# Pair convolution, four-direction selective scan, linear attention and feed-forward layers

A Trainium2 kernel in raw Bass, and a series of changes to it. Each change is traced through the code, then its result is given.

Each engine runs its own loop over `NB` = 4 samples, and counting semaphores from `EVENTS` with thresholds that grow with `s` order the engines. The sync engine loads `x0`, waits for `fo3`, stores `xb` and waits for that store. Within a sample, PE does the matmuls and transposes into the four PSUM tensors, while the scalar, vector and pool engines do activations, elementwise work and padding in the shared buffers `V`, `Y`, `T` and `TMP`. A runtime value `flat` selects `flat_scan` or `full_scan`, and the path taken raises the other path's counts so that later thresholds still match. Many of the waits on an engine's own earlier results go through the `Chain` counters `dve_own` and `act_own`.

## The inputs

The reference program's inputs, by name, type and shape:

~~~text
x: float32 [4, 96, 32, 32]
L0_conv_weight: float32 [96, 96, 96]
L0_conv_bias: float32 [96]
L0_conv_mask: float32 [96, 96, 96]
L1_conv_in_proj_w: float32 [384, 96]
L1_conv_conv_w: float32 [192, 1, 3, 3]
L1_conv_conv_b: float32 [192]
L1_conv_x_proj_w: float32 [4, 38, 192]
L1_conv_dt_proj_w: float32 [4, 192, 6]
L1_conv_dt_proj_b: float32 [4, 192]
L1_conv_A_log: float32 [4, 192, 16]
L1_conv_Ds: float32 [4, 192]
L1_conv_ln_g: float32 [192]
L1_conv_ln_b: float32 [192]
L1_conv_c1_w: float32 [384, 192, 1, 1]
L1_conv_c1_b: float32 [384]
L1_conv_bn1_g: float32 [384]
L1_conv_bn1_b: float32 [384]
L1_conv_bn1_m: float32 [384]
L1_conv_bn1_v: float32 [384]
L1_conv_c2_w: float32 [384, 1, 3, 3]
L1_conv_c2_b: float32 [384]
L1_conv_bn2_g: float32 [384]
L1_conv_bn2_b: float32 [384]
L1_conv_bn2_m: float32 [384]
L1_conv_bn2_v: float32 [384]
L1_conv_c3_w: float32 [96, 384, 1, 1]
L1_conv_c3_b: float32 [96]
L1_conv_se1_w: float32 [48, 96]
L1_conv_se1_b: float32 [48]
L1_conv_se2_w: float32 [96, 48]
L1_conv_se2_b: float32 [96]
L2_attn_Wqkv: float32 [96, 288]
L2_attn_bqkv: float32 [288]
L2_attn_Wff: float32 [96, 96]
L2_attn_bff: float32 [96]
L2_ffn_W1: float32 [384, 96]
L2_ffn_b1: float32 [384]
L2_ffn_W2: float32 [96, 384]
L2_ffn_b2: float32 [96]
L3_attn_Wqkv: float32 [96, 288]
L3_attn_bqkv: float32 [288]
L3_attn_Wff: float32 [96, 96]
L3_attn_bff: float32 [96]
L3_ffn_W1: float32 [384, 96]
L3_ffn_b1: float32 [384]
L3_ffn_W2: float32 [96, 384]
L3_ffn_b2: float32 [96]
~~~

## The kernel

This version passes the check below. Parts that the changes do not touch are left out, as marked.

~~~python
from contextlib import ExitStack
import numpy as np
import concourse.bass as bass
from concourse import mybir
ALU = mybir.AluOpType
ACT = mybir.ActivationFunctionType
F32 = mybir.dt.float32
I32 = mybir.dt.int32
BF16 = mybir.dt.bfloat16
F16 = mybir.dt.float16
F8 = mybir.dt.float8e5
AX = mybir.AxisListType.X
NB, C, HW = 4, 96, 32
L = HW * HW
HL = L // 2
PW = HW + 2
E, R, N, K = 192, 6, 16, 4
EB = E - 128
Q = 32
HID = 4 * C
NH, D = 6, C // 6
CH = 128
NCH = L // CH
NT = 6
GN_EPS, LN_EPS, BN_EPS, PHI_EPS = 1e-5, 1e-5, 1e-5, 1e-12
FLAT = 2.0 ** -26
OFF01 = [[(0, [Q + 4 * t + q] * Q) for q in range(4)] for t in range(8)]
OFF2 = [[(q % 2, [2 * Q + 2 * t + q // 2] * Q) for q in range(4)] for t in range(16)]
DIAG = [[[(j, [Q * j + (r + 4 * t + q) % Q for r in range(Q)]) for q in range(4)] for t in range(5)] for j in range(3)]
PAIRS = [(OFF01[t], 0, 1, t) for t in range(8)] + [(OFF2[t], 3, 2, 8 + t) for t in range(16)] \
    + [(DIAG[j][t], j, j, 24 + t) for j in range(3) for t in range(5)]
NPAIR = len(PAIRS)
NSEL = 29
REPLICA = [[0, 0, 0, 0], [1, 1, 1, 1], [2, 2, 2, 2], [0, 1, 0, 1]]
def pair_index():
    c = np.zeros((128, NPAIR), np.int64)
    d = np.zeros((128, NPAIR), np.int64)
    seen = set()
    use = np.zeros((128, NPAIR), bool)
    for t, (rows, _, _, _) in enumerate(PAIRS):
        for q, (blk, ds) in enumerate(rows):
            for r in range(Q):
                a, b = Q * blk + r, ds[r]
                c[Q * q + r, t], d[Q * q + r, t] = a, b
                key = (min(a, b), max(a, b))
                if key not in seen:
                    seen.add(key)
                    use[Q * q + r, t] = True
    assert len(seen) == C * (C + 1) // 2
    return c, d, use
COLS = {}
NCOL = 0
# ... lines 53 to 59 left out
WEIGHTS = [
    ("cols", (128, NCOL), F32), ("pair_w", (128, NPAIR * C), F32), ("pair_m", (128, NPAIR * C), F32),
    ("pair_wt", (128, NPAIR * C), F32), ("pair_mt", (128, NPAIR * C), F32),
    ("w_in", (C, 448), F32), ("w_xp", (128, 512), F32), ("w_dt", (128, E), F32),
    ("w_c1", (128, 2 * 384), F32), ("w_c3", (128, 3 * C), F32), ("w_se1", (C, 48), F32), ("w_se2", (48, C), F32),
    ("w_qkv2", (C, 3 * C), F32), ("w_ff2", (C, C), F32), ("b_kv2", (1, 2 * 2 * C), F32),
    ("w_1_2", (C, HID), F32), ("w_2_2", (128, 3 * C), F32),
    ("w_qkv3", (C, 3 * C), F32), ("w_ff3", (C, C), F32), ("b_kv3", (1, 2 * 2 * C), F32),
    ("w_1_3", (C, HID), F32), ("w_2_3", (128, 3 * C), F32),
]
CONSTS = [
    ("k_sel", (C, NSEL * 128), BF16), ("k_rep", (C, 4 * 128), F32), ("k_grp", (C, C), F32), ("k_one", (128, 128), F32),
    ("k_id", (128, 128), F32), ("k_tri", (128, 128), F32), ("k_fold", (128, 64), F32), ("k_head", (C, C), F32),
    ("k_use", (128, 2 * NPAIR), F32),
]
EVENTS = """setup_w setup_dma pair_dma x_in out_dma setup pair_sym pad_zero
 g0_sum g0_mean g0_nm g0_sq g0_var g0_ve g0_rs g0_xn g1_sum g1_mean g1_nm g1_sq g1_var g1_ve g1_rs g1_xn
 pooled rep_mm rep_hi rep_sb rep_split pair_bc pair_pp pair_mm l0_out
 inproj xi_pad z_sb conv xi_sig xi_done xs_pool xs_act proj proj_act proj_dve
 dt_mm dt_x dt_nabs dt_u dt_w dt_t dt_t2 dt_pool dt_v dt_sum dec_max dec_tr flag
 f_tr f_vt f_g f_gm f_h f_hs f_y f_yo path_dve
 s_sel s_bc s_act s_step s_pre s_out setup_act c_rows
 comb fold ys lm_mean lm_xc lm_sq lm_var lm_rs lm_u c1_mm c1_act c2_dve c2_act c3_mm t3 se1 se1_r se2 se2_e l1_out
 a2_mean a2_xc a2_sq a2_var a2_rs a2_xn kv2 q2 kvs2 vk2 vkm2 m12 m1s2 att2 ao2
 b2_mean b2_xc b2_sq b2_var b2_rs b2_xn up2 up16_2 up8_2 dn2 dn16_2 fo2
 a3_mean a3_xc a3_sq a3_var a3_rs a3_xn kv3 q3 kvs3 vk3 vkm3 m13 m1s3 att3 ao3
 b3_mean b3_xc b3_sq b3_var b3_rs b3_xn up3 up16_3 up8_3 dn3 dn16_3 fo3
 dve_own act_own pool_own""".split()
ACT_OWN, DVE_OWN = 20, 108
SETUP = 16 * (len([n for n, _, _ in WEIGHTS if not n.startswith("pair")]) + len(CONSTS))
def hybrid_kernel(nc, x_dram, out_dram, w, k):
    with ExitStack() as ctx:
        def sb(name, shape, dt=F32):
            return ctx.enter_context(nc.sbuf_tensor(name, shape, dt))
        ev = {n: ctx.enter_context(nc.semaphore(n)) for n in EVENTS}
        pa = ctx.enter_context(nc.psum_tensor("pa", [128, L], F32))
        pb = ctx.enter_context(nc.psum_tensor("pb", [128, L], F32))
        pc = ctx.enter_context(nc.psum_tensor("pc", [128, L], F32))
        px = ctx.enter_context(nc.psum_tensor("px", [128, L], F32))
        ps3 = [pa, pb, pc]
        W = {n: sb(n, [shape[0], shape[1]]) for n, shape, _ in WEIGHTS
             if not n.startswith("pair") and not n.startswith("w_1_") and not n.startswith("w_2_")
             and not n.startswith("b_kv")}
        KC = {n: sb(n, [shape[0], shape[1]], dt) for n, shape, dt in CONSTS}
# ... lines 104 to 123 left out
        V = sb("V", [128, NT * L])
        Y = sb("Y", [128, NT * L])
        T = sb("T", [128, 2 * L])
        TMP = sb("TMP", [128, 9 * L])
        def wait_alone(engine, sem, value):
            with engine.register() as reg:
                engine.reg_mov(reg, value)
                engine.wait_ge(ev["setup"], 1)
                engine.wait_ge(sem, reg)
        def row(buf, i, rows=128):
            return buf[0:rows, i * L:(i + 1) * L]
        def col(name, i=0, rows=128, base=0):
            o = COLS[name] + i
            return cols[base:base + rows, o:o + 1]
        def img(ap):
            return ap.rearrange("p (h w) -> p h w", w=HW)
        def c_dir(d, c):
            return TMP[:, (5 + d) * L + c * CH:(5 + d) * L + (c + 1) * CH]
        def flip_img(ap):
            return ap.rearrange("p (w h) -> p h w", h=HW)
        D_S1, D_B1, D_S2, D_B2, D_DSA, D_DSB, D_NSE2, D_B1Q, D_B2Q, D_EPS, D_SIG, D_AMAX = 0, 3, 6, 9, 12, 13, 14, 15, 21, 23, 24, 25
        D_ONE = 31
        D_TMP = 32
        def dcol(i, rows=128):
            return derived[0:rows, i:i + 1]
# ... lines 149 to 154 left out
        h16 = [row(Y, m).bitcast(F16)[:, 0:L] for m in range(3)]
        hb = [row(V, 3 + m).bitcast(F16)[:, 0:L] for m in range(3)]
        h8 = [row(Y, 3 + m).bitcast(F8)[:, 0:L] for m in range(3)]
        y16, yb16 = row(V, 0, C).bitcast(F16)[:, 0:L], row(Y, 0, C).bitcast(F16)[:, 0:L]
        block = ctx.enter_context(nc.Block())
        @block.sync
        def _(sp):
            for n in W:
                sp.dma_start(W[n][:, :], w[n][:, :]).then_inc(ev["setup_w"], 16)
            for n, _, _ in CONSTS:
                sp.dma_start(KC[n][:, :], k[n][:, :]).then_inc(ev["setup_w"], 16)
            for i in (2, 3):
                sp.dma_start(bkv[i][:, :], w[f"b_kv{i}"].broadcast_to([128, 4 * C])).then_inc(ev["setup_w"], 16)
                sp.dma_start(xa[:, (i - 2) * HID:(i - 1) * HID], w[f"w_1_{i}"][:, :]).then_inc(ev["setup_w"], 16)
                sp.dma_start(row(z, 0)[:, (i - 2) * 3 * C:(i - 1) * 3 * C], w[f"w_2_{i}"][:, :]).then_inc(ev["setup_w"], 16)
            n = NPAIR * C
            for dst, name in ((wsym[:, :], "pair_w"), (V[:, 0:n], "pair_m"), (Y[:, 0:n], "pair_wt"), (TMP[:, 0:n], "pair_mt")):
                sp.dma_start(dst, w[name][:, :]).then_inc(ev["pair_dma"], 16)
            with sp.Fori(0, NB) as s:
                sp.wait_ge(ev["l0_out"], s * 2)
                sp.dma_start(x0[:, :], x_dram[bass.ds(s, 1), :, :].rearrange("a c l -> (a c) l")).then_inc(ev["x_in"], 16)
                sp.wait_ge(ev["fo3"], s + 1)
                sp.dma_start(out_dram[bass.ds(s, 1), :, :].rearrange("a c l -> (a c) l"), xb[:, :]).then_inc(ev["out_dma"], 16)
                wait_alone(sp, ev["out_dma"], s * 16 + 16)
        @block.tensor
        def _(pe):
            mm = nc.tensor.matmul
            def group_norm(g, s):
                pe.wait_ge(ev[g + "_sum"], s + 1)
                mm(px[0:C, 0:1], KC["k_grp"][:, :], tiny[0:C, 0:1], start=True, stop=True).then_inc(ev[g + "_mean"], 1)
                pe.wait_ge(ev[g + "_sq"], s + 1)
                mm(px[0:C, 1:2], KC["k_grp"][:, :], tiny[0:C, 2:3], start=True, stop=True).then_inc(ev[g + "_var"], 1)
            def layer_norm(g, s, x, sq, ready):
                pe.wait_ge(ev[ready], s + 1)
                for h in range(2):
                    last = mm(pa[0:C, h * HL:(h + 1) * HL], KC["k_one"][0:C, 0:C], x[:, h * HL:(h + 1) * HL], start=True, stop=True)
                last.then_inc(ev[g + "_mean"], 1)
                pe.wait_ge(ev[g + "_sq"], s + 1)
                for h in range(2):
                    last = mm(pb[0:C, h * HL:(h + 1) * HL], KC["k_one"][0:C, 0:C], sq[:, h * HL:(h + 1) * HL], start=True, stop=True)
                last.then_inc(ev[g + "_var"], 1)
            def layer0(s):
                group_norm("g0", s)
# ... lines 198 to 207 left out
                for h in range(2):
                    for t in range(NPAIR + 1):
                        n = h * NPAIR + t
                        if t < NPAIR:
                            _, _, blk, sel = PAIRS[t]
                            if t:
                                pe.wait_ge(ev["pair_pp"], s * 2 * NPAIR + n)
                            mm(px[:, HL:L], KC["k_sel"][:, sel * 128:(sel + 1) * 128],
                               split[:, blk * L + h * HL:blk * L + (h + 1) * HL], start=True, stop=True).then_inc(ev["pair_bc"], 1)
                        if t:
                            pe.wait_ge(ev["pair_pp"], s * 2 * NPAIR + n)
                            if t == 1 and h:
                                pe.wait_ge(ev["l0_out"], s * 2 + 1)
                            mm(px[0:C, 0:HL], wsym[:, (t - 1) * C:t * C], pp[:, ((n - 1) % 2) * HL:((n - 1) % 2 + 1) * HL],
                               start=(t == 1), stop=(t == NPAIR)).then_inc(ev["pair_mm"], 1)
            def layer1_in(s):
# ... lines 224 to 233 left out
                for t in range(2):
                    for h in range(2):
                        cs = slice(h * HL, (h + 1) * HL)
                        mm(ps3[t][:, cs], W["w_xp"][:, t * 128:(t + 1) * 128], xiA[:, cs], start=True, stop=False)
                        last = mm(ps3[t][:, cs], W["w_xp"][0:EB, 256 + t * 128:256 + (t + 1) * 128], xiB[:, cs],
# ... lines 239 to 242 left out
                for j in range(NT):
# ... lines 244 to 246 left out
                    for h in range(2):
                        cs = slice(h * HL, (h + 1) * HL)
                        if j < K:
                            last = mm(p[:, cs], W["w_dt"][Q * j:Q * j + Q, 0:128], T[Q * j:Q * j + Q, cs], start=True, stop=True)
# ... lines 251 to 258 left out
            def flat_scan(s):
# ... lines 260 to 262 left out
                def turn(c):
                    cs = slice(c * CH, (c + 1) * CH)
                    if c:
                        pe.wait_ge(ev["f_vt"], s * NCH + c)
                    for j in range(NT):
                        pe.transpose(pa[:, j * 128:(j + 1) * 128], V[:, j * L + c * CH:j * L + (c + 1) * CH], KC["k_id"][:, :])
                    pe.transpose(pa[:, 768:896], T[:, cs], KC["k_id"][:, :]).then_inc(ev["f_tr"], 1)
                    if c:
                        pe.wait_ge(ev["f_gm"], s * NCH + c)
                    for d in range(K):
                        last = mm(pb[:, d * 128:(d + 1) * 128], T[:, cs], c_dir(d, c), start=True, stop=True)
                    last.then_inc(ev["f_g"], 1)
                pe.wait_ge(ev["c_rows"], s * 5 + 5)
                turn(0)
                for c in range(NCH):
# ... lines 278 to 305 left out
            def full_scan(s):
                for j in range(NT):
                    with pe.Fori(0, N) as n:
                        at = s * NT * N + j * N + n
                        pe.wait_ge(ev["s_sel"], at + 1)
                        for i, p in enumerate((pa, pb)):
                            for h in range(2):
                                last = mm(p[:, h * HL:(h + 1) * HL], TMP[:, 7 * L:7 * L + 128],
                                          T[:, i * L + h * HL:i * L + (h + 1) * HL], start=True, stop=True)
                        last.then_inc(ev["s_bc"], 1)
            def layer1_out(s):
                pe.wait_ge(ev["comb"], s + 1)
# ... lines 318 to 341 left out
                for m in range(3):
                    pe.wait_ge(ev["c2_act"], s * 3 + m + 1)
                    for h in range(2):
                        last = mm(pa[0:C, h * HL:(h + 1) * HL], W["w_c3"][:, m * C:(m + 1) * C],
# ... lines 346 to 351 left out
            def attention(i, s, x, ready):
                g = f"a{i}"
                layer_norm(g, s, x, row(V, 1, C), ready)
                pe.wait_ge(ev[g + "_xn"], s + 1)
                xn, wq, kv = row(V, 2, C), W[f"w_qkv{i}"], Y[:, 0:NCH * 2 * C].rearrange("p (c n) -> p c n", c=NCH)
                for h in range(2):
                    last = mm(pc[0:C, h * HL:(h + 1) * HL], wq[:, 0:C], xn[:, h * HL:(h + 1) * HL], start=True, stop=True)
                last.then_inc(ev[f"q{i}"], 1)
                for c in range(NCH):
                    p, o = (pa, pb)[c // 4], ((c % 4) // 2) * HL + (c % 2) * 2 * C
                    last = mm(p[:, o:o + 2 * C], xn[:, c * CH:(c + 1) * CH], wq[:, C:3 * C], start=True, stop=True)
                last.then_inc(ev[f"kv{i}"], 1)
                pe.wait_ge(ev[f"kvs{i}"], s + 1)
                for c in range(NCH):
                    last = mm(pa[0:C, 0:C], kv[:, c, C:2 * C], kv[:, c, 0:C], start=(c == 0), stop=(c == NCH - 1))
                last.then_inc(ev[f"vk{i}"], 1)
                pe.wait_ge(ev[f"vkm{i}"], s + 1)
                mm(pb[0:C, 0:C], vk_sb, W[f"w_ff{i}"][:, :], start=True, stop=True).then_inc(ev[f"m1{i}"], 1)
                pe.wait_ge(ev[f"m1s{i}"], s + 1)
                for h in range(2):
                    last = mm(pc[0:C, h * HL:(h + 1) * HL], m1_sb, row(V, 3, C)[:, h * HL:(h + 1) * HL], start=True, stop=True)
                last.then_inc(ev[f"att{i}"], 1)
# ... lines 374 to 390 left out
            with pe.Fori(0, NB) as s:
# ... lines 392 to 395 left out
                with pe.If(flat):
                    flat_scan(s)
                    pe.sem_inc(ev["s_bc"], NT * N)
                with pe.Else():
                    full_scan(s)
                    for n in ("f_tr", "f_g", "f_h", "f_y"):
                        pe.sem_inc(ev[n], NCH)
                layer1_out(s)
                attention(2, s, xb[:, :], "l1_out")
# ... lines 405 to 408 left out
        def _(act):
            fn = nc.scalar.activation
            own = Chain(act, ev["act_own"], ACT_OWN, wait_alone)
            def group_norm(g, s, x, junk):
                act.wait_ge(ev[g + "_nm"], s + 1)
                fn(junk, x, ACT.Square, bias=tiny[0:C, 1:2], accum_out=tiny[0:C, 2:3]).then_inc(ev[g + "_sq"], 1)
                act.wait_ge(ev[g + "_ve"], s + 1)
                own(fn(tiny[0:C, 4:5], tiny[0:C, 3:4], ACT.Ln), s)
                fn(tiny[0:C, 4:5], tiny[0:C, 4:5], ACT.Exp, scale=-0.5).then_inc(ev[g + "_rs"], 1)
            def inverse_root(g, s, rows, var, scale):
                act.wait_ge(ev[g + "_var"], s + 1)
                own(fn(row(Y, 4, rows), var, ACT.Ln, scale=scale, bias=dcol(D_EPS, rows)), s)
                own(fn(row(Y, 4, rows), row(Y, 4, rows), ACT.Exp, scale=-0.5), s)
                fn(row(Y, 5, rows), row(Y, 4, rows), ACT.Square).then_inc(ev[g + "_rs"], 1)
            def layer_norm(g, s):
                act.wait_ge(ev[g + "_xc"], s + 1)
                fn(row(V, 1, C), row(V, 0, C), ACT.Square).then_inc(ev[g + "_sq"], 1)
                inverse_root(g, s, C, pb[0:C, :], -1.0)
            def layer0(s):
                act.wait_ge(ev["x_in"], s * 16 + 16)
                group_norm("g0", s, x0[:, :], pooled[:, :])
                for j in range(4):
                    act.wait_ge(ev["rep_mm"], s * 4 + j + 1)
                    fn(row(rep, j), px[:, :], ACT.Copy).then_inc(ev["rep_sb"], 1)
                    if j < 3:
                        act.wait_ge(ev["rep_sb"], s * 4 + j + 1)
                        fn(split[:, j * L:(j + 1) * L], rep[0:C, j * L:(j + 1) * L], ACT.Copy).then_inc(ev["rep_hi"], 1)
# ... lines 436 to 451 left out
                fn(flip_img(V[0:64, 5 * L:6 * L]), img(lo), ACT.Copy).then_inc(ev["xs_act"], 1)
                fn(flip_img(V[64:128, 5 * L:6 * L])[:, ::-1, ::-1], img(hi), ACT.Copy).then_inc(ev["xs_act"], 1)
                for d in range(K):
                    act.wait_ge(ev["proj"], s * 2 + 1)
                    to_order(fn_copy, T[Q * d:Q * d + Q, 0:L], pa[Q * d:Q * d + Q, :], d).then_inc(ev["proj_act"], 1)
                for j in range(NT):
                    act.wait_ge(ev["dt_mm"], s * NT + j + 1)
                    if j >= 2:
                        act.wait_ge(ev["dt_t2"], s * NT + j - 1)
                    fn(row(TMP, j % 2), ps3[j % 3][:, :], ACT.Identity, bias=col("dt_b", j)).then_inc(ev["dt_x"], 1)
                    act.wait_ge(ev["dt_nabs"], s * NT + j + 1)
                    own(fn(row(TMP, 2 + j % 2), row(TMP, 2 + j % 2), ACT.Exp), s)
                    fn(row(Y, j), row(TMP, 2 + j % 2), ACT.Ln, bias=one_col).then_inc(ev["dt_u"], 1)
                    if j:
                        sum_dt(j - 1, s)
                sum_dt(NT - 1, s)
            def sum_dt(j, s):
                act.wait_ge(ev["dt_pool"], s * NT + j + 1)
                act.wait_ge(ev["dt_sum"], s * NT + j)
                fn(row(TMP, 7), row(Y, j), ACT.Copy, accum_out=ssum[:, j:j + 1]).then_inc(ev["dt_sum"], 1)
            def fn_copy(out, in_):
                return fn(out, in_, ACT.Copy)
            def flat_scan(s):
                def out(c):
                    act.wait_ge(ev["f_y"], s * NCH + c + 1)
                    fn(Y[:, :].rearrange("p (j l) -> p j l", j=NT)[:, :, c * CH:(c + 1) * CH],
                       pc[:, 0:NT * CH].rearrange("p (j l) -> p j l", j=NT), ACT.Copy).then_inc(ev["f_yo"], 1)
                for c in range(NCH):
                    act.wait_ge(ev["f_tr"], s * NCH + c + 1)
                    if c >= 2:
                        act.wait_ge(ev["f_y"], s * NCH + c - 1)
                    fn(TMP[:, (c % 2) * 896:(c % 2 + 1) * 896], pa[:, 0:896], ACT.Copy).then_inc(ev["f_vt"], 1)
                    if c:
                        out(c - 1)
                out(NCH - 1)
            def full_scan(s):
                for j in range(NT):
                    with act.Fori(0, N) as n:
                        at = s * NT * N + j * N + n
                        act.wait_ge(ev["s_sel"], at + 1)
                        fn(row(TMP, 1), row(Y, j), ACT.Exp, scale=tiny[:, 12:13])
                        fn(row(TMP, 2), row(TMP, 0), ACT.Sigmoid, scale=tiny[:, 12:13], bias=dcol(D_SIG)).then_inc(ev["s_act"], 1)
            def layer1_out(s):
                act.wait_ge(ev["lm_xc"], s + 1)
# ... lines 496 to 503 left out
                for m in range(3):
                    act.wait_ge(ev["c2_dve"], s * 3 + m + 1)
                    fn(row(Y, m), row(TMP, 4 + m), ACT.Relu, scale=dcol(D_S2 + m), bias=dcol(D_B2 + m)).then_inc(ev["c2_act"], 1)
                act.wait_ge(ev["c3_mm"], s + 1)
                fn(row(V, 2, C), pa[0:C, :], ACT.Identity, bias=col("c3_b", 0, C), accum_out=tiny[0:C, 9:10]).then_inc(ev["t3"], 1)
# ... lines 509 to 512 left out
            def attention(i, s):
                layer_norm(f"a{i}", s)
                act.wait_ge(ev[f"q{i}"], s + 1)
                own(fn(row(V, 3, C), pc[0:C, :], ACT.Identity, bias=col(f"bq{i}", 0, C)), s)
                act.wait_ge(ev[f"m1{i}"], s + 1)
                fn(m1_sb, pb[0:C, 0:C], ACT.Copy).then_inc(ev[f"m1s{i}"], 1)
            def feed_forward(i, s):
                layer_norm(f"b{i}", s)
                for m in range(3):
                    act.wait_ge(ev[f"up{i}"], s * 3 + m + 1)
                    fn(h16[m], ps3[m][:, :], ACT.Copy).then_inc(ev[f"up16_{i}"], 1)
                act.wait_ge(ev[f"dn{i}"], s + 1)
                fn(y16, pa[0:C, :], ACT.Copy).then_inc(ev[f"dn16_{i}"], 1)
            one_col = dcol(D_ONE)
            act.wait_ge(ev["setup_dma"], 1)
            own.k0(fn(derived[:, D_TMP + 6:D_TMP + 12], derived[:, D_TMP:D_TMP + 6], ACT.Ln))
            fn(derived[:, D_TMP + 6:D_TMP + 12], derived[:, D_TMP + 6:D_TMP + 12], ACT.Exp, scale=-0.5).then_inc(ev["setup_act"], 1)
            act.wait_ge(ev["setup"], 1)
            with act.Fori(0, NB) as s:
# ... lines 532 to 536 left out
                with act.If(flat):
                    flat_scan(s)
                    act.sem_inc(ev["s_act"], NT * N)
                with act.Else():
                    full_scan(s)
                    for n in ("f_vt", "f_yo"):
                        act.sem_inc(ev[n], NCH)
                layer1_out(s)
                for i in (2, 3):
# ... lines 546 to 549 left out
        def _(dve):
# ... lines 551 to 553 left out
            def newton(g, s, out, first, square, value):
                own(v.tensor_tensor(square, square, value, mul), s)
                own(v.tensor_scalar(square, square, -0.5, 1.5, mul, add), s)
                own(v.tensor_tensor(out, first, square, mul), s)
# ... lines 558 to 570 left out
            def layer_norm(g, s, x, out):
                dve.wait_ge(ev[g + "_mean"], s + 1)
                v.tensor_tensor(row(V, 0, C), x, pa[0:C, :], add).then_inc(ev[g + "_xc"], 1)
                dve.wait_ge(ev[g + "_rs"], s + 1)
                sq = row(Y, 5, C)
                own(v.scalar_tensor_tensor(sq, pb[0:C, :], LN_EPS, sq, sub, mul), s)
                own(v.tensor_scalar(sq, sq, 0.5, 1.5, mul, add), s)
                own(v.tensor_tensor(sq, sq, row(Y, 4, C), mul), s, out.dtype == F8)
                if out.dtype == F8:
                    v.tensor_tensor(out, row(V, 0, C), sq, mul, saturate=False).then_inc(ev[g + "_xn"], 1)
                else:
                    v.tensor_tensor(out, row(V, 0, C), sq, mul).then_inc(ev[g + "_xn"], 1)
            def layer0(s):
# ... lines 584 to 593 left out
                for j in range(3):
# ... lines 595 to 598 left out
                    own(v.tensor_copy(sp[2 * Q:C, :], r[2 * Q:C, :]), s)
                    v.tensor_tensor(sp[2 * Q:C, :], r[2 * Q:C, :], sp[2 * Q:C, :], sub).then_inc(ev["rep_split"], 1)
                    dve.wait_ge(ev["rep_split"], s * 3 + j + 1)
                dve.wait_ge(ev["rep_sb"], s * 4 + 4)
                for h in range(2):
# ... lines 604 to 613 left out
                    v.scalar_tensor_tensor(xa[:, cs], px[0:C, 0:HL], col("bias0", 0, C), x0[:, cs], add, add) \
                        .then_inc(ev["l0_out"], 1)
                dve.wait_ge(ev["l0_out"], s * 2 + 2)
            def depthwise(s, acc, pad, w, done):
                for t in range(9):
                    src = pad[:, t // 3:t // 3 + HW, t % 3:t % 3 + HW]
                    if t == 0:
                        ins = v.tensor_scalar(img(acc), src, col(*w(t)), None, mul)
                    else:
                        ins = v.scalar_tensor_tensor(img(acc), src, col(*w(t)), img(acc), mul, add)
                    if t < 8:
                        own(ins, s)
                ins.then_inc(ev[done], 1)
            def layer1_in(s):
# ... lines 628 to 638 left out
                for j in range(NT + 1):
# ... lines 640 to 649 left out
                    if j:
# ... lines 651 to 655 left out
                        v.tensor_tensor(row(V, j - 1), row(V, j - 1), row(Y, j - 1), mul).then_inc(ev["dt_v"], 1)
                dve.wait_ge(ev["dt_sum"], s * NT + NT)
                own(v.tensor_tensor(ssum[:, 0:NT], ssum[:, 0:NT], derived[:, D_AMAX:D_AMAX + NT], mul), s)
                v.reduce_max(tiny[:, 8:9], ssum[:, 0:NT], AX).then_inc(ev["dec_max"], 1)
# ... lines 660 to 682 left out
            def full_scan(s):
                S, a, q, g, h, acc = (row(TMP, i) for i in range(6))
                ident = KC["k_id"]
                dve.wait_ge(ev["c_rows"], s * 5 + 5)
                for j in range(NT):
                    pre = (s * NT + j) * 3
                    v.memset(row(TMP, 6), 0.0).then_inc(ev["s_pre"], 1)
                    v.memset(acc, 0.0).then_inc(ev["s_pre"], 1)
                    dve.wait_ge(ev["s_pre"], pre + 2)
                    v.tensor_tensor_scan(S, row(Y, j), row(TMP, 6), 0.0, add, add).then_inc(ev["s_pre"], 1)
                    wait_alone(dve, ev["s_pre"], pre + 3)
                    with dve.Fori(0, N) as n:
                        at = s * NT * N + j * N + n
# ... lines 696 to 699 left out
                        v.tensor_scalar(tiny[:, 12:13], cols[:, bass.ds(n + (COLS["A_log"] + j * N), 1)], -1.0, None, mul) \
                            .then_inc(ev["s_sel"], 1)
                        dve.wait_ge(ev["s_act"], at + 1)
                        v.tensor_tensor(g, row(V, j), q, mul).then_inc(ev["s_step"], 1)
                        dve.wait_ge(ev["s_step"], at * 5 + 1)
                        dve.wait_ge(ev["s_bc"], at + 1)
                        v.tensor_tensor(g, g, pa[:, :], mul).then_inc(ev["s_step"], 1)
                        dve.wait_ge(ev["s_step"], at * 5 + 2)
                        v.tensor_tensor_scan(h, a, g, 0.0, mul, add).then_inc(ev["s_step"], 1)
                        dve.wait_ge(ev["s_step"], at * 5 + 3)
                        v.tensor_tensor(h, h, pb[:, :], mul).then_inc(ev["s_step"], 1)
                        dve.wait_ge(ev["s_step"], at * 5 + 4)
                        v.tensor_tensor(acc, acc, h, add).then_inc(ev["s_step"], 1)
                        dve.wait_ge(ev["s_step"], at * 5 + 5)
                    v.tensor_copy(row(Y, j), acc).then_inc(ev["s_out"], 1)
                    dve.wait_ge(ev["s_out"], s * NT + j + 1)
            def layer1_out(s):
                dve.wait_ge(ev["f_yo"], s * NCH + NCH)
                dve.wait_ge(ev["s_out"], s * NT + NT)
                y = [row(Y, j) for j in range(NT)]
                t1, t2, ysA, tB, ysB = (row(V, i) for i in range(5))
# ... lines 721 to 731 left out
                own(v.scalar_tensor_tensor(xcA, pb[:, :], C / E, ysA, mul, add), s)
                v.scalar_tensor_tensor(xcB, pb[0:EB, :], C / E, ysB[0:EB, :], mul, add).then_inc(ev["lm_xc"], 1)
                dve.wait_ge(ev["lm_rs"], s + 1)
                rs, sq = row(Y, 4), row(Y, 5)
                own(v.tensor_scalar(t1, pc[:, :], -C / E, LN_EPS, mul, add), s)
                newton("lm", s, sq, rs, sq, t1)
                own(v.scalar_tensor_tensor(xcA, xcA, col("ln_g", 0), sq, mul, mul), s)
                own(v.scalar_tensor_tensor(xcB, xcB, col("ln_g", 1, EB), sq[0:EB, :], mul, mul), s)
                dve.wait_ge(ev["z_sb"], s * 2 + 2)
                v.scalar_tensor_tensor(row(V, 0), xcA, col("ln_b", 0), row(z, 0), add, mul)
                v.scalar_tensor_tensor(row(V, 1, EB), xcB, col("ln_b", 1, EB), row(z, 1, EB), add, mul).then_inc(ev["lm_u"], 1)
                for m in range(3):
                    dve.wait_ge(ev["c1_act"], s * 3 + m + 1)
                    depthwise(s, row(TMP, 4 + m), pads2[:, m], lambda t, m=m: ("c2_w", 9 * m + t), "c2_dve")
                dve.wait_ge(ev["se2_e"], s + 1)
                own(v.tensor_scalar(tiny[0:C, 11:12], tiny[0:C, 11:12], 1.0, None, add), s)
                own(v.reciprocal(tiny[0:C, 11:12], tiny[0:C, 11:12]), s)
                own(v.tensor_scalar(tiny[0:C, 11:12], tiny[0:C, 11:12], 1.0, None, add), s)
                dve.wait_ge(ev["out_dma"], s * 16)
                v.scalar_tensor_tensor(xb[:, :], row(V, 2, C), tiny[0:C, 11:12], xa[:, :], mul, add).then_inc(ev["l1_out"], 1)
                dve.wait_ge(ev["l1_out"], s + 1)
            def attention(i, s):
                layer_norm(f"a{i}", s, xb[:, :], row(V, 2, C))
                dve.wait_ge(ev[f"kv{i}"], s + 1)
                bias = bkv[i][:, :].rearrange("p (a n) -> p a n", a=1).broadcast_to([128, 2, 4 * C])
                for h, p in enumerate((pa, pb)):
                    last = v.tensor_tensor(Y[:, h * 8 * C:(h + 1) * 8 * C].rearrange("p (b n) -> p b n", b=2),
                                           p[:, :].rearrange("p (b n) -> p b n", b=2)[:, :, 0:4 * C], bias, add)
                last.then_inc(ev[f"kvs{i}"], 1)
                dve.wait_ge(ev[f"vk{i}"], s + 1)
                v.tensor_tensor(vk_sb, pa[0:C, 0:C], KC["k_head"][:, :], mul).then_inc(ev[f"vkm{i}"], 1)
                dve.wait_ge(ev[f"att{i}"], s + 1)
                v.scalar_tensor_tensor(xa[:, :], pc[0:C, :], col(f"bff{i}", 0, C), xb[:, :], add, add).then_inc(ev[f"ao{i}"], 1)
                dve.wait_ge(ev[f"ao{i}"], s + 1)
            def feed_forward(i, s):
                layer_norm(f"b{i}", s, xa[:, :], x8)
                for m in range(3):
                    dve.wait_ge(ev[f"up16_{i}"], s * 3 + m + 1)
                    own(v.tensor_scalar(hb[m], h16[m], dcol(D_B1Q + 3 * (i - 2) + m), 0.0, add, ALU.max), s, True)
                    v.tensor_copy(h8[m], hb[m], saturate=False).then_inc(ev[f"up8_{i}"], 1)
                dve.wait_ge(ev[f"dn16_{i}"], s + 1)
                own(v.tensor_scalar(yb16, y16, dcol(D_B2Q + i - 2, C), None, add), s)
                v.tensor_tensor(xb[:, :], xa[:, :], yb16, add).then_inc(ev[f"fo{i}"], 1)
                dve.wait_ge(ev[f"fo{i}"], s + 1)
# ... lines 776 to 782 left out
            last.then_inc(ev["setup_dma"], 1)
            dve.wait_ge(ev["setup_act"], 1)
            ve, r, t = (derived[:, D_TMP + 6 * i:D_TMP + 6 * i + 6] for i in range(3))
            o(v.tensor_tensor(t, r, r, mul))
# ... lines 787 to 790 left out
                def three(n):
                    return cols[:, COLS[n]:COLS[n] + 3]
# ... lines 793 to 821 left out
            with dve.Fori(0, NB) as s:
# ... lines 823 to 827 left out
                with dve.If(flat):
                    flat_scan(s)
                    dve.sem_inc(ev["s_sel"], NT * N)
                    dve.sem_inc(ev["s_step"], NT * N * 5)
                    dve.sem_inc(ev["s_pre"], NT * 3)
                    dve.sem_inc(ev["s_out"], NT)
                with dve.Else():
                    full_scan(s)
                    for n in ("f_gm", "f_hs"):
                        dve.sem_inc(ev[n], NCH)
                layer1_out(s)
                for i in (2, 3):
                    attention(i, s)
                    feed_forward(i, s)
                own.end()
        @block.gpsimd
        def _(pool):
            g = nc.gpsimd
            pool.wait_ge(ev["setup"], 1)
            with pool.Fori(0, NB) as s:
                wait_alone(pool, ev["c2_act"], s * 3)
                g.memset(TMP[:, 0:2 * PW * PW], 0.0).then_inc(ev["pad_zero"], 1)
                wait_alone(pool, ev["xi_done"], s * 2 + 1)
                src = row(V, 0)
                g.tensor_copy(row(V, 1), src[:, ::-1]).then_inc(ev["xs_pool"], 1)
                g.tensor_copy(flip_img(row(V, 2)), img(src)).then_inc(ev["xs_pool"], 1)
                g.tensor_copy(flip_img(row(V, 3))[:, ::-1, ::-1], img(src)).then_inc(ev["xs_pool"], 1)
                for j in range(NT):
                    pool.wait_ge(ev["dt_t2"], s * NT + j + 1)
                    g.tensor_tensor(row(Y, j), row(Y, j), row(TMP, 5 + j % 2), ALU.add).then_inc(ev["dt_pool"], 1)
                wait_alone(pool, ev["dt_sum"], s * NT + NT)
                g.memset(TMP[:, 5 * L:9 * L], 0.0).then_inc(ev["c_rows"], 1)
                wait_alone(pool, ev["c_rows"], s * 5 + 1)
                for d in range(K):
                    r = slice(Q * d, Q * d + Q)
                    g.tensor_copy(TMP[r, (5 + d) * L:(6 + d) * L], T[r, L:2 * L]).then_inc(ev["c_rows"], 1)
                wait_alone(pool, ev["comb"], s + 1)
                g.memset(TMP[:, 0:PAD3], 0.0).then_inc(ev["pad_zero"], 1)
class Chain:
    def __init__(self, engine, sem, per, wait_alone):
        self.engine, self.sem, self.per, self.wait_alone, self.k, self.base = engine, sem, per, wait_alone, 0, 0
    def k0(self, ins):
        ins.then_inc(self.sem, 1)
        self.base += 1
        self.engine.wait_ge(self.sem, self.base)
    def start(self):
        self.k = 0
    def __call__(self, ins, s, alone=False):
        ins.then_inc(self.sem, 1)
        self.k += 1
        wait = self.wait_alone if alone else type(self.engine).wait_ge
        wait(self.engine, self.sem, s * self.per + (self.base + self.k))
    def end(self):
        assert self.k == self.per, (self.k, self.per)
def to_order(copy, out, src, d):
    if d == 0:
        return copy(out, src)
    if d == 1:
        return copy(out, src[:, ::-1])
    dst = out.rearrange("p (w h) -> p h w", h=HW)
    return copy(dst if d == 2 else dst[:, ::-1, ::-1], src.rearrange("p (h w) -> p h w", w=HW))
def build(nc):
    x = nc.dram_tensor("x_dram", (NB, C, L), F32, kind="ExternalInput").ap()
    w = {n: nc.dram_tensor(n + "_dram", shape, dt, kind="ExternalInput").ap() for n, shape, dt in WEIGHTS}
    k = {n: nc.dram_tensor(n + "_dram", shape, dt, kind="ExternalInput").ap() for n, shape, dt in CONSTS}
    out = nc.dram_tensor("out_dram", (NB, C, L), F32, kind="ExternalOutput").ap()
    hybrid_kernel(nc, x, out, w, k)
def constants():
    import ml_dtypes
    f = np.float32
    sel = np.zeros((C, NSEL, 128), f)
    for rows, _, _, m in PAIRS:
        for q, (_, ds) in enumerate(rows):
            for r, d in enumerate(ds):
                sel[d % Q::Q, m, Q * q + r] = 1.0
    rep = np.zeros((C, 4, 128), f)
    for m, blocks in enumerate(REPLICA):
        for q, b in enumerate(blocks):
            rep[Q * b:Q * b + Q, m, Q * q:Q * q + Q] = np.eye(Q, dtype=f)
    grp = np.arange(C) // 3
    c, d, use = pair_index()
    return {
        "k_sel": sel.reshape(C, -1).astype(ml_dtypes.bfloat16),
        "k_rep": rep.reshape(C, -1),
        "k_grp": np.where(grp[:, None] == grp[None, :], -1.0 / (3 * L), 0.0).astype(f),
        "k_one": np.full((128, 128), -1.0 / C, f),
        "k_id": np.eye(128, dtype=f),
        "k_tri": np.triu(np.ones((128, 128), f)),
        "k_fold": np.tile(np.eye(64, dtype=f), (2, 1)),
        "k_head": np.where(np.arange(C)[:, None] // D == np.arange(C)[None, :] // D, D ** -0.5, 0.0).astype(f),
        "k_use": np.concatenate([use, use & (c != d)], axis=1).astype(f),
    }
def layout(i):
    f = np.float32
    out = {}
    cols = np.zeros((128, NCOL), f)
    def put(name, a, at=0, base=0):
        a = np.asarray(a, f).reshape(a.shape[0], -1)
        o = COLS[name] + at
        cols[base:base + a.shape[0], o:o + a.shape[1]] = a
    def put_ab(name, a, n=1):
        put(name, a[:128])
        for b in (0, 64):
            put(name, a[128:], n, b)
    def put_m(name, a, n=1):
        for m in range(3):
            put(name, a[128 * m:128 * (m + 1)], n * m)
    put_ab("conv_w", i["L1_conv_conv_w"].reshape(E, 9), 9)
    put_ab("conv_b", i["L1_conv_conv_b"])
    put_ab("ln_g", i["L1_conv_ln_g"])
# ... lines 938 to 948 left out
    for c in (1, 2):
        put_m(f"c{c}_b", i[f"L1_conv_c{c}_b"])
        for t in "gbmv":
            put_m(f"bn{c}_{t}", i[f"L1_conv_bn{c}_{t}"])
    put_m("c2_w", i["L1_conv_c2_w"].reshape(2 * E, 9), 9)
    put("c3_b", i["L1_conv_c3_b"])
    put("se1_b", i["L1_conv_se1_b"])
    put("se2_b", i["L1_conv_se2_b"])
    put("bias0", i["L0_conv_bias"])
    for l in (2, 3):
# ... lines 959 to 964 left out
        out[f"b_kv{l}"] = np.tile(i[f"L{l}_attn_bqkv"][C:], 2)[None]
        out[f"w_1_{l}"] = i[f"L{l}_ffn_W1"].T
        out[f"w_2_{l}"] = i[f"L{l}_ffn_W2"].reshape(C, 3, 128).transpose(2, 1, 0).reshape(128, -1)
    out["cols"] = cols
    c, d, _ = pair_index()
    for name, a in (("w", i["L0_conv_weight"]), ("m", i["L0_conv_mask"])):
        a = a.transpose(1, 2, 0)
        out["pair_" + name] = a[c, d].reshape(128, -1)
        out["pair_" + name + "t"] = a[d, c].reshape(128, -1)
    win = i["L1_conv_in_proj_w"].T
    out["w_in"] = np.concatenate([win[:, :128], win[:, 128:E], win[:, 128:]], axis=1)
# ... lines 976 to 979 left out
    xp[:E, 1, :, 0:N] = xpw[:, R + N:].transpose(2, 0, 1)
    out["w_xp"] = np.concatenate([xp[:128].reshape(128, 256), xp[128:].reshape(128, 256)], axis=1)
    wdt = np.zeros((K, Q, E), f)
    wdt[:, N:N + R] = i["L1_conv_dt_proj_w"].transpose(0, 2, 1)
    out["w_dt"] = wdt.reshape(128, E)
    c1 = np.zeros((256, 2 * E), f)
    c1[:E] = i["L1_conv_c1_w"].reshape(2 * E, E).T
    out["w_c1"] = np.concatenate([c1[:128], c1[128:]], axis=1)
    out["w_c3"] = i["L1_conv_c3_w"].reshape(C, 3, 128).transpose(2, 1, 0).reshape(128, -1)
    out["w_se1"] = i["L1_conv_se1_w"].T
    out["w_se2"] = i["L1_conv_se2_w"].T
    return out
def kernel(**inputs):
    import concourse.bacc as bacc
    from concourse.bass_utils import run_bass_kernel_spmd
    inputs = {n: np.asarray(a) for n, a in inputs.items()}
    nc = bacc.Bacc("TRN2", target_bir_lowering=False, num_devices=1)
    build(nc)
    arrays = {"x": inputs["x"].reshape(NB, C, L), **layout(inputs), **constants()}
    arrays = {n + "_dram": np.ascontiguousarray(a) for n, a in arrays.items()}
    r = run_bass_kernel_spmd(nc, [arrays], core_ids=[0])
    return r.results[0]["out_dram"].reshape(NB, C, HW, HW)
~~~

## The check

Each version is built for the chip and then run in the instruction-level simulator with its race detector on. The run must end, and the outputs must be finite and agree with the reference within bounds. A version can fail by a data race (a PSUM bank conflict among them), a semaphore race, a deadlock, NaN or inf, wrong values, a read of memory that it has not written, or a refusal by the build. The simulator fills memory that was never written with NaN and refuses most reads of bytes that still belong to an earlier tile.

## Change 1, to the kernel above

~~~diff
--- before.py
+++ after.py
@@ -78,7 +78,7 @@
  inproj xi_pad z_sb conv xi_sig xi_done xs_pool xs_act proj proj_act proj_dve
  dt_mm dt_x dt_nabs dt_u dt_w dt_t dt_t2 dt_pool dt_v dt_sum dec_max dec_tr flag
  f_tr f_vt f_g f_gm f_h f_hs f_y f_yo path_dve
- s_sel s_bc s_act s_step s_pre s_out setup_act c_rows
+ s_sel s_bc s_act s_step s_pre s_out setup_act c_rows xb_free
  comb fold ys lm_mean lm_xc lm_sq lm_var lm_rs lm_u c1_mm c1_act c2_dve c2_act c3_mm t3 se1 se1_r se2 se2_e l1_out
  a2_mean a2_xc a2_sq a2_var a2_rs a2_xn kv2 q2 kvs2 vk2 vkm2 m12 m1s2 att2 ao2
  b2_mean b2_xc b2_sq b2_var b2_rs b2_xn up2 up16_2 up8_2 dn2 dn16_2 fo2
@@ -170,8 +170,8 @@
             n = NPAIR * C
             for dst, name in ((wsym[:, :], "pair_w"), (V[:, 0:n], "pair_m"), (Y[:, 0:n], "pair_wt"), (TMP[:, 0:n], "pair_mt")):
                 sp.dma_start(dst, w[name][:, :]).then_inc(ev["pair_dma"], 16)
+            sp.sem_inc(ev["xb_free"], 1)
             with sp.Fori(0, NB) as s:
-                sp.wait_ge(ev["l0_out"], s * 2)
                 sp.dma_start(x0[:, :], x_dram[bass.ds(s, 1), :, :].rearrange("a c l -> (a c) l")).then_inc(ev["x_in"], 16)
                 sp.wait_ge(ev["fo3"], s + 1)
                 sp.dma_start(out_dram[bass.ds(s, 1), :, :].rearrange("a c l -> (a c) l"), xb[:, :]).then_inc(ev["out_dma"], 16)
@@ -467,7 +467,8 @@
                 sum_dt(NT - 1, s)
             def sum_dt(j, s):
                 act.wait_ge(ev["dt_pool"], s * NT + j + 1)
-                act.wait_ge(ev["dt_sum"], s * NT + j)
+                if j:
+                    act.wait_ge(ev["dt_sum"], s * NT + j)
                 fn(row(TMP, 7), row(Y, j), ACT.Copy, accum_out=ssum[:, j:j + 1]).then_inc(ev["dt_sum"], 1)
             def fn_copy(out, in_):
                 return fn(out, in_, ACT.Copy)
@@ -747,7 +748,7 @@
                 own(v.tensor_scalar(tiny[0:C, 11:12], tiny[0:C, 11:12], 1.0, None, add), s)
                 own(v.reciprocal(tiny[0:C, 11:12], tiny[0:C, 11:12]), s)
                 own(v.tensor_scalar(tiny[0:C, 11:12], tiny[0:C, 11:12], 1.0, None, add), s)
-                dve.wait_ge(ev["out_dma"], s * 16)
+                dve.wait_ge(ev["xb_free"], s + 1)
                 v.scalar_tensor_tensor(xb[:, :], row(V, 2, C), tiny[0:C, 11:12], xa[:, :], mul, add).then_inc(ev["l1_out"], 1)
                 dve.wait_ge(ev["l1_out"], s + 1)
             def attention(i, s):
@@ -845,7 +846,6 @@
             g = nc.gpsimd
             pool.wait_ge(ev["setup"], 1)
             with pool.Fori(0, NB) as s:
-                wait_alone(pool, ev["c2_act"], s * 3)
                 g.memset(TMP[:, 0:2 * PW * PW], 0.0).then_inc(ev["pad_zero"], 1)
                 wait_alone(pool, ev["xi_done"], s * 2 + 1)
                 src = row(V, 0)
@@ -863,6 +863,7 @@
                     g.tensor_copy(TMP[r, (5 + d) * L:(6 + d) * L], T[r, L:2 * L]).then_inc(ev["c_rows"], 1)
                 wait_alone(pool, ev["comb"], s + 1)
                 g.memset(TMP[:, 0:PAD3], 0.0).then_inc(ev["pad_zero"], 1)
+                wait_alone(pool, ev["c2_act"], s * 3 + 3)
 class Chain:
     def __init__(self, engine, sem, per, wait_alone):
         self.engine, self.sem, self.per, self.wait_alone, self.k, self.base = engine, sem, per, wait_alone, 0, 0
~~~

The change adds a semaphore `xb_free` that replaces `out_dma` in the vector engine's wait before it writes `xb`, drops the `l0_out` wait before the `x0` load, skips the `dt_sum` wait at `j == 0`, and moves the pool's `c2_act` wait to the loop's end. Two things are to be checked: whether `x0` is reloaded only after its last read, and whether `xb_free` reaches `s + 1` in every sample.

The sync engine starts the load of `x0` for a later sample only after the previous trip's `sp.wait_ge(ev["fo3"], s + 1)` and its `out_dma` wait. The vector engine raises `fo3` at the end of `feed_forward`. Earlier in that sample its `layer0` reads `x0` and then stands at `dve.wait_ge(ev["l0_out"], s * 2 + 2)`. The scalar engine's Square of `x0` raises `g0_sq`, which PE awaits before its later matmuls. All these reads end before the reload.

`sp.sem_inc(ev["xb_free"], 1)` stands before `with sp.Fori(0, NB) as s:`, and the sync loop body holds no increment of it. The count becomes 1 and stays there. In sample 0 the vector engine needs 1 and passes.

In sample 1, `dve.wait_ge(ev["xb_free"], s + 1)` needs 2. The vector engine stops before it raises `l1_out` to 2, so PE stands at `l1_out`, the scalar engine at `a2_xc`, and the sync engine at `fo3` for 2. All three wait for the vector engine, and none can raise `xb_free`: the machine deadlocks.

Verdict: it deadlocks.

Result: the version deadlocked.

~~~text
DeadlockException: Deadlock detected!
simulate(): machine quiescent with 47 timeline(s) still parked — deadlock:
  core 0 I-1202: parked on DeviceAcquire { device: Engine { engine: PE, component: WAIT_STAGE }, role: OTHER, parts: DeviceParts { mask: 65535, mode: 0 } }
  core 0 I-1202: parked on SemWait { wait: SyncWait { sync_type: semaphore, id: 194, ant_name: Some("l1_out"), wait_mode: sem_ge_reg, wait_value: None, wait_reg: Some("PE_tmp_117") }, receive_overhead_ns: 29 }
  core 0 I-1203: parked on DeviceAcquire { device: Engine { engine: PE, component: WAIT_STAGE }, role: OTHER, parts: DeviceParts { mask: 65535, mode: 0 } }
  core 0 I-1205: parked on DeviceAcquire { device: Engine { engine: PE, component: WAIT_STAGE }, role: OTHER, parts: DeviceParts { mask: 65535, mode: 0 } }
[cut]
~~~

## Change 2, to the kernel above

~~~diff
--- before.py
+++ after.py
@@ -78,7 +78,7 @@
  inproj xi_pad z_sb conv xi_sig xi_done xs_pool xs_act proj proj_act proj_dve
  dt_mm dt_x dt_nabs dt_u dt_w dt_t dt_t2 dt_pool dt_v dt_sum dec_max dec_tr flag
  f_tr f_vt f_g f_gm f_h f_hs f_y f_yo path_dve
- s_sel s_bc s_act s_step s_pre s_out setup_act c_rows
+ s_sel s_bc s_act s_step s_pre s_out setup_act c_rows xb_free
  comb fold ys lm_mean lm_xc lm_sq lm_var lm_rs lm_u c1_mm c1_act c2_dve c2_act c3_mm t3 se1 se1_r se2 se2_e l1_out
  a2_mean a2_xc a2_sq a2_var a2_rs a2_xn kv2 q2 kvs2 vk2 vkm2 m12 m1s2 att2 ao2
  b2_mean b2_xc b2_sq b2_var b2_rs b2_xn up2 up16_2 up8_2 dn2 dn16_2 fo2
@@ -170,12 +170,13 @@
             n = NPAIR * C
             for dst, name in ((wsym[:, :], "pair_w"), (V[:, 0:n], "pair_m"), (Y[:, 0:n], "pair_wt"), (TMP[:, 0:n], "pair_mt")):
                 sp.dma_start(dst, w[name][:, :]).then_inc(ev["pair_dma"], 16)
+            sp.sem_inc(ev["xb_free"], 1)
             with sp.Fori(0, NB) as s:
-                sp.wait_ge(ev["l0_out"], s * 2)
                 sp.dma_start(x0[:, :], x_dram[bass.ds(s, 1), :, :].rearrange("a c l -> (a c) l")).then_inc(ev["x_in"], 16)
                 sp.wait_ge(ev["fo3"], s + 1)
                 sp.dma_start(out_dram[bass.ds(s, 1), :, :].rearrange("a c l -> (a c) l"), xb[:, :]).then_inc(ev["out_dma"], 16)
                 wait_alone(sp, ev["out_dma"], s * 16 + 16)
+                sp.sem_inc(ev["xb_free"], 1)
         @block.tensor
         def _(pe):
             mm = nc.tensor.matmul
@@ -747,7 +748,7 @@
                 own(v.tensor_scalar(tiny[0:C, 11:12], tiny[0:C, 11:12], 1.0, None, add), s)
                 own(v.reciprocal(tiny[0:C, 11:12], tiny[0:C, 11:12]), s)
                 own(v.tensor_scalar(tiny[0:C, 11:12], tiny[0:C, 11:12], 1.0, None, add), s)
-                dve.wait_ge(ev["out_dma"], s * 16)
+                dve.wait_ge(ev["xb_free"], s + 1)
                 v.scalar_tensor_tensor(xb[:, :], row(V, 2, C), tiny[0:C, 11:12], xa[:, :], mul, add).then_inc(ev["l1_out"], 1)
                 dve.wait_ge(ev["l1_out"], s + 1)
             def attention(i, s):
~~~

The change adds a semaphore `xb_free`, raised by the sync engine before its loop and after each `out_dma` wait, makes the vector engine wait on it before writing `xb`, and drops the `l0_out` wait before the `x0` load. Two things are to be checked: whether `xb_free` reaches `s + 1` only once the previous output DMA has read `xb`, and whether every read of `x0` precedes its next load.

`xb_free` is raised once before the sync loop and once per trip, after `wait_alone(sp, ev["out_dma"], s * 16 + 16)`. When the store of sample `s - 1` has completed, its count is 1 + `s`, exactly what `dve.wait_ge(ev["xb_free"], s + 1)` needs. One store is in flight at a time, and the Trainium skill's page "DMA: Bandwidth & Descriptors" says that the full 16 means all data has landed, so `xb` has been read. Sample 0 needs 1, which is there before any store. No count is short, and no write of `xb` comes early.

`x0` is read by the scalar engine's Square, which raises `g0_sq`, and by the vector engine's `layer0`, which ends at `dve.wait_ge(ev["l0_out"], s * 2 + 2)`. PE awaits `g0_sq` before the matmuls that raise `att2`, and the vector engine awaits `att2` before it raises `fo3`. The sync engine passes `sp.wait_ge(ev["fo3"], s + 1)` before the next trip's load. Both reads are therefore over when `x0` is overwritten.

Verdict: it passes the check.

Result: the version passed the check.

## Change 3, on top of change 2

~~~diff
--- before.py
+++ after.py
@@ -468,7 +468,8 @@
                 sum_dt(NT - 1, s)
             def sum_dt(j, s):
                 act.wait_ge(ev["dt_pool"], s * NT + j + 1)
-                act.wait_ge(ev["dt_sum"], s * NT + j)
+                if j:
+                    act.wait_ge(ev["dt_sum"], s * NT + j)
                 fn(row(TMP, 7), row(Y, j), ACT.Copy, accum_out=ssum[:, j:j + 1]).then_inc(ev["dt_sum"], 1)
             def fn_copy(out, in_):
                 return fn(out, in_, ACT.Copy)
@@ -846,7 +847,6 @@
             g = nc.gpsimd
             pool.wait_ge(ev["setup"], 1)
             with pool.Fori(0, NB) as s:
-                wait_alone(pool, ev["c2_act"], s * 3)
                 g.memset(TMP[:, 0:2 * PW * PW], 0.0).then_inc(ev["pad_zero"], 1)
                 wait_alone(pool, ev["xi_done"], s * 2 + 1)
                 src = row(V, 0)
@@ -864,6 +864,7 @@
                     g.tensor_copy(TMP[r, (5 + d) * L:(6 + d) * L], T[r, L:2 * L]).then_inc(ev["c_rows"], 1)
                 wait_alone(pool, ev["comb"], s + 1)
                 g.memset(TMP[:, 0:PAD3], 0.0).then_inc(ev["pad_zero"], 1)
+                wait_alone(pool, ev["c2_act"], s * 3 + 3)
 class Chain:
     def __init__(self, engine, sem, per, wait_alone):
         self.engine, self.sem, self.per, self.wait_alone, self.k, self.base = engine, sem, per, wait_alone, 0, 0
~~~

The change skips the `dt_sum` wait in `sum_dt` when `j` is 0 and moves the pool's `c2_act` wait from the loop's start, at `s * 3`, to its end, at `s * 3 + 3`. Two things are to be checked: whether `sum_dt(0)` writes `row(TMP, 7)` and `ssum` only after their earlier accesses have finished, and whether the first `memset` of `TMP` follows all earlier uses of those bytes.

`sum_dt(0)` still waits for `dt_pool` at `s * NT + 1`. The pool raises that count only after its previous trip, in which it passed the `dt_sum` wait for all `s` * 6 earlier sums. Those sums have finished with `row(TMP, 7)`. The pool's clearing and copies of that row precede `c_rows` at five per sample, awaited by PE in `flat_scan` and by the vector engine in `full_scan`. PE's reads of the row precede `q2`, because matmuls complete in program order, and the scalar engine awaited `q2`. The vector engine's `reduce_max` of `ssum` stands ahead of `a2_xc` in its FIFO queue, and the scalar engine awaited that too.

The first `memset` of sample `s` writes 2 * 34 * 34 = 2312 columns. The pool's wait at the end of trip `s - 1` asks for `c2_act` at `s * 3`. Each `c2_act` follows a `c2_dve`, raised by the last tap of `depthwise` over `pads2`, so the padded images have been used. The last trip asks for 12, which 4 * 3 increments reach, and all three pool memsets of a trip come before that wait.

Verdict: it passes the check.

Result: the version passed the check.

## Change 4, on top of change 3

~~~diff
--- before.py
+++ after.py
@@ -749,7 +749,7 @@
                 own(v.tensor_scalar(tiny[0:C, 11:12], tiny[0:C, 11:12], 1.0, None, add), s)
                 own(v.reciprocal(tiny[0:C, 11:12], tiny[0:C, 11:12]), s)
                 own(v.tensor_scalar(tiny[0:C, 11:12], tiny[0:C, 11:12], 1.0, None, add), s)
-                dve.wait_ge(ev["xb_free"], s + 1)
+                dve.wait_ge(ev["out_dma"], s * 16)
                 v.scalar_tensor_tensor(xb[:, :], row(V, 2, C), tiny[0:C, 11:12], xa[:, :], mul, add).then_inc(ev["l1_out"], 1)
                 dve.wait_ge(ev["l1_out"], s + 1)
             def attention(i, s):
~~~

The change makes the vector engine's wait before its write of `xb` in `layer1_out` a wait for `out_dma` at `s * 16` instead of `xb_free` at `s + 1`, and leaves the increments of `xb_free` in place. Two things are to be checked: whether `out_dma` at `s * 16` proves that the previous output DMA has finished reading `xb`, and whether the increments of `xb_free` are sound without a waiter.

The sync engine issues the store of `xb` after `fo3`, adds 16 to `out_dma` with it, and stands at `wait_alone(sp, ev["out_dma"], s * 16 + 16)` before the next trip. Only one store is ever in flight, so no later store can supply part of an earlier one's count. The Trainium skill's page "DMA: Bandwidth & Descriptors" states that only the full 16 means all data has landed. `dve.wait_ge(ev["out_dma"], s * 16)` in sample `s` therefore passes when all `s` earlier stores have read `xb`. In sample 0 the threshold is 0 and no store exists. Two engines may wait on one count, since a wait does not change it, and the write of `xb` follows the read.

`xb_free` is raised by the sync engine alone: once before the loop and once in each of four trips, 5 in all. An increment blocks nobody, and the threshold `s + 1` that used this count is replaced by the `out_dma` wait. The increments are plain steps in the sync stream, and no buffer access rests on them.

Verdict: it passes the check.

Result: the version passed the check.

## Change 5, on top of change 3

~~~diff
--- before.py
+++ after.py
@@ -170,8 +170,8 @@
             n = NPAIR * C
             for dst, name in ((wsym[:, :], "pair_w"), (V[:, 0:n], "pair_m"), (Y[:, 0:n], "pair_wt"), (TMP[:, 0:n], "pair_mt")):
                 sp.dma_start(dst, w[name][:, :]).then_inc(ev["pair_dma"], 16)
-            sp.sem_inc(ev["xb_free"], 1)
             with sp.Fori(0, NB) as s:
+                sp.wait_ge(ev["l0_out"], s * 2)
                 sp.dma_start(x0[:, :], x_dram[bass.ds(s, 1), :, :].rearrange("a c l -> (a c) l")).then_inc(ev["x_in"], 16)
                 sp.wait_ge(ev["fo3"], s + 1)
                 sp.dma_start(out_dram[bass.ds(s, 1), :, :].rearrange("a c l -> (a c) l"), xb[:, :]).then_inc(ev["out_dma"], 16)
~~~

The change removes the increment of `xb_free` before the sync engine's loop and puts back the wait for `l0_out` at `s * 2` before the load of `x0`. Two things are to be checked: whether the `l0_out` wait is satisfied in every sample once `x0` has been read, and whether `xb_free` reaches `s + 1` by the time `layer1_out` needs it in every sample.

`layer0` raises `l0_out` twice per sample, once for each `h`, and the vector engine waits for `s * 2 + 2` there. The sync engine's threshold `s * 2` is 0 in sample 0 and passes at once. In a later sample the preceding `fo3` wait already lies behind that vector engine wait, so the restored line is always met after `x0` has been read.

With the increment before the loop gone, `xb_free` starts at 0. Its one remaining increment follows `wait_alone(sp, ev["out_dma"], s * 16 + 16)`, so it first rises after the store of sample 0. That store follows `sp.wait_ge(ev["fo3"], s + 1)`, and `fo3` is raised by the vector engine at the end of `feed_forward`.

In sample 0 the vector engine reaches `dve.wait_ge(ev["xb_free"], s + 1)` and needs 1 while the count is 0. It has not raised `l1_out`, so PE stands at `l1_out` for 1 and the scalar engine at `a2_xc` for 1. `fo3` stays 0, so the sync engine cannot store or raise `xb_free`. The circle is closed in the first sample.

Verdict: it deadlocks.

Result: the version deadlocked.

~~~text
DeadlockException: Deadlock detected!
simulate(): machine quiescent with 47 timeline(s) still parked — deadlock:
  core 0 I-1205: parked on DeviceAcquire { device: Engine { engine: PE, component: WAIT_STAGE }, role: OTHER, parts: DeviceParts { mask: 65535, mode: 0 } }
  core 0 I-1205: parked on SemWait { wait: SyncWait { sync_type: semaphore, id: 194, ant_name: Some("l1_out"), wait_mode: sem_ge_reg, wait_value: None, wait_reg: Some("PE_tmp_120") }, receive_overhead_ns: 29 }
  core 0 I-1206: parked on DeviceAcquire { device: Engine { engine: PE, component: WAIT_STAGE }, role: OTHER, parts: DeviceParts { mask: 65535, mode: 0 } }
  core 0 I-1208: parked on DeviceAcquire { device: Engine { engine: PE, component: WAIT_STAGE }, role: OTHER, parts: DeviceParts { mask: 65535, mode: 0 } }
[cut]
~~~

## Change 6, to the kernel above

~~~diff
--- before.py
+++ after.py
@@ -467,7 +467,8 @@
                 sum_dt(NT - 1, s)
             def sum_dt(j, s):
                 act.wait_ge(ev["dt_pool"], s * NT + j + 1)
-                act.wait_ge(ev["dt_sum"], s * NT + j)
+                if j:
+                    act.wait_ge(ev["dt_sum"], s * NT + j)
                 fn(row(TMP, 7), row(Y, j), ACT.Copy, accum_out=ssum[:, j:j + 1]).then_inc(ev["dt_sum"], 1)
             def fn_copy(out, in_):
                 return fn(out, in_, ACT.Copy)
~~~

The change makes the scalar engine's wait on `dt_sum` in `sum_dt` conditional, so that it is left out when `j` is 0. Two things are to be checked: whether `sum_dt(0)` writes `row(TMP, 7)` only after every access to it in the previous sample has finished, and whether its write of `ssum[:, 0:1]` follows the previous sample's last use of that column.

Among the writes of `row(TMP, 7)` in sample `s - 1` are six sums, then the pool's `memset` of `TMP[:, 5 * L:9 * L]` and its copy for `d` = 2, and PE reads the row in the scan. The pool waits for `dt_sum` at six per sample before that `memset`. `sum_dt(0)` keeps `act.wait_ge(ev["dt_pool"], s * NT + j + 1)`, raised by the pool a trip later, so the `s` * 6 sums that the skipped wait counted are over. The pool's writes precede `c_rows`, five per sample, awaited before either scan reads. PE's reads precede `q2`, which the scalar engine awaited in that sample: the Trainium skill's page "TensorE: Matmul & The Clock Gate" has matmuls complete in program order.

`ssum[:, 0:1]` is last used by the vector engine's `tensor_tensor`, awaited through `own`, and by its `reduce_max`. `dt_sum` is raised by the scalar engine's sums, so the skipped wait did not order those uses. The vector queue is strict FIFO, `a2_xc` comes later in it, and the scalar engine awaited `a2_xc` in sample `s - 1`. The new write follows them.

Verdict: it passes the check.

Result: the version passed the check.
